# A change to a kernel

A Trainium2 kernel in raw Bass. Each change is traced through the code before it is run; then its result is given, and at the end why.

## The inputs

From the reference program:

~~~python
kernel_name = 'mk_macaron_d4_jaxref_r8_7e680e'
~~~

The reference program's inputs, by name, type and shape:

~~~text
L0_attn_x: float32 [4, 1024, 128]
L0_attn_Wq: float32 [128, 128]
L0_attn_Wk: float32 [128, 128]
L0_attn_Wv: float32 [128, 128]
L0_attn_Wfc: float32 [128, 128]
L0_ffn_router_w: float32 [8, 128]
L0_ffn_w1: float32 [8, 512, 128]
L0_ffn_b1: float32 [8, 512]
L0_ffn_w2: float32 [8, 128, 512]
L0_ffn_b2: float32 [8, 128]
L1_attn_w_qkv: float32 [128, 384]
L1_attn_w_out: float32 [128, 128]
L1_attn_b_out: float32 [128]
L1_ffn_w_gate: int32 [384, 128]
L1_ffn_w_up: int32 [384, 128]
L1_ffn_w_down: int32 [128, 384]
L2_attn_Wq: float32 [128, 128]
L2_attn_bq: float32 [128]
L2_attn_Wk: float32 [128, 128]
L2_attn_bk: float32 [128]
L2_attn_Wv: float32 [128, 128]
L2_attn_bv: float32 [128]
L2_attn_gamma: float32 []
L2_ffn_router_w: float32 [128, 8]
L2_ffn_router_b: float32 [8]
L2_ffn_w1: float32 [8, 128, 512]
L2_ffn_b1: float32 [8, 512]
L2_ffn_w2: float32 [8, 512, 128]
L2_ffn_b2: float32 [8, 128]
L3_attn_time_maa_x: float32 [128]
L3_attn_time_maa_w: float32 [128]
L3_attn_time_maa_k: float32 [128]
L3_attn_time_maa_v: float32 [128]
L3_attn_time_maa_r: float32 [128]
L3_attn_time_maa_g: float32 [128]
L3_attn_time_maa_w1: float32 [128, 160]
L3_attn_time_maa_w2: float32 [5, 32, 128]
L3_attn_time_decay: float32 [128]
L3_attn_time_decay_w1: float32 [128, 64]
L3_attn_time_decay_w2: float32 [64, 128]
L3_attn_time_faaaa: float32 [16, 8]
L3_attn_W_r: float32 [128, 128]
L3_attn_W_k: float32 [128, 128]
L3_attn_W_v: float32 [128, 128]
L3_attn_W_g: float32 [128, 128]
L3_attn_W_o: float32 [128, 128]
L3_attn_ln_gamma: float32 [128]
L3_attn_ln_beta: float32 [128]
L3_ffn_W_r: float32 [128, 128]
L3_ffn_W_k: float32 [128, 128]
L3_ffn_W_v: float32 [128, 128]
L3_ffn_mu_r: float32 [128]
L3_ffn_mu_k: float32 [128]
~~~

## The kernel

This version passes the check below. Parts that the changes do not touch are left out, as marked.

~~~python
from contextlib import ExitStack
import numpy as np
import concourse.bass as bass
import concourse.mybir as mybir
F32 = mybir.dt.float32
BF16 = mybir.dt.bfloat16
I32 = mybir.dt.int32
U32 = mybir.dt.uint32
ALU = mybir.AluOpType
ACT = mybir.ActivationFunctionType
AX = mybir.AxisListType
P = 128
B, S, D = 4, 1024, 128
T = B * S
CH = 512
TPC = CH // P
NCH = T // CH
E = 8
# ... lines 19 to 23 left out
TOPK = 2
# ... lines 25 to 32 left out
def need(eng, sem, count):
    if isinstance(count, int) and count <= 0:
        return
    eng.wait_ge(sem, count)
# ... lines 37 to 41 left out
    def __init__(self, eng, sem, start):
        self.eng, self.sem, self.count = eng, sem, start
# ... lines 44 to 48 left out
class Scope(ExitStack):
    stale = []
    def __init__(self, nc):
        super().__init__()
        self.nc, self.sems = nc, []
        self.callback(self.leave)
    def leave(self):
        Scope.stale = Scope.stale + self.sems
    def sem(self, name):
        self.sems.append(self.nc.alloc_semaphore(name))
        return self.sems[-1]
    def block(self):
        if Scope.stale:
            self.nc.clear_and_free_semaphores(Scope.stale)
            Scope.stale = []
        return self.enter_context(self.nc.Block(no_gpsimd_drain=True))
class Net:
    pass
def open_net(nc, st, ins):
    n = Net()
    n.ins = ins
    def sb(name, shape, dt=F32):
        return st.enter_context(nc.sbuf_tensor(name, shape, dt))
    n.x = sb("x", [P, T])
    n.xnT = [sb("xnT0", [P, T]), sb("xnT1", [P, T])]
    n.pos = sb("pos", [P, NTT * TOPK], U32)
# ... lines 75 to 92 left out
    n.bank = [st.enter_context(nc.psum_tensor(f"bank{i}", [P, 512], F32)) for i in range(8)]
# ... lines 94 to 96 left out
    n.L1_wqk = sb("L1_wqk", [P, 4, D])
    n.L1_wv, n.L1_wout, n.L1_bout = sb("L1_wv", [P, D]), sb("L1_wout", [P, D]), sb("L1_bout", [P, D])
# ... lines 99 to 108 left out
class Norm:
    def __init__(self, nc, st, net, tag, dest, route, across=False, settled=False, joint=False, deep=False):
        self.across, self.settled, self.joint = across, settled, joint
        def sb(name, shape, dt=F32):
            return st.enter_context(nc.sbuf_tensor(f"{tag}_norm_{name}", shape, dt))
        def sem(name):
            return st.sem(f"{tag}_norm_{name}")
        self.nc, self.net, self.dest, self.route = nc, net, dest, route
        self.moments = sb("moments", [P, TPC, 6])
        self.depth = 2 if deep else 1
# ... lines 119 to 135 left out
        self.turned, self.kept, self.x_whole = sem("turned"), sem("kept"), sem("x_whole")
# ... lines 137 to 201 left out
    def spread(self, act, c):
        nc = self.nc
        act.wait_ge(self.shift_ready, c + 1)
        if self.route:
            need(act, self.turned, c - XRING + 1)
            need(act, self.scattered[c % XRING], 16 * TPC * TOPK * (c // XRING))
        elif not self.settled:
            need(act, self.turned, c - self.depth + 1)
        x, rows = self.view(self.net.x, c), self.turned_rows(c)
        for i in range(TPC):
            ins = nc.scalar.activation(rows[:, i, :], x[:, i, :], ACT.Identity, bias=self.small(self.shifts, c)[:, i:i + 1],
                                       scale=self.rstd_at(c)[:, i:i + 1])
        ins.then_inc(self.xn_ready, 1)
# ... lines 215 to 219 left out
        ins = self.nc.scalar.activation(rows[:, i, :], x[:, i, :], ACT.Identity,
                                        bias=self.small(self.shifts, c)[:, i:i + 1],
                                        scale=self.rstd_at(c)[:, i:i + 1])
# ... lines 223 to 240 left out
        src = self.rbank[:, 0:TPC * E].rearrange("p (t e) -> p t e", e=E)
# ... lines 242 to 273 left out
        pos = self.view(self.net.pos, c, TOPK)
# ... lines 275 to 292 left out
        nc, net = self.nc, self.net
# ... lines 294 to 393 left out
        nc, net = self.nc, self.net
# ... lines 395 to 413 left out
    def keep(self, act, c, spread=True):
# ... lines 415 to 439 left out
    def all_act(self, act, c):
        self.keep(act, c)
# ... lines 442 to 446 left out
def every_round(body, tail=None):
# ... lines 448 to 451 left out
def deep_rounds(body, tail):
    for c in range(NCH):
        body(c, min(c, 2))
    tail(NCH - 1)
# ... lines 456 to 458 left out
def is_last(c, count=NCH):
    return isinstance(c, int) and c == count - 1
# ... lines 461 to 463 left out
    def __init__(self, rw=None, rb=None):
        self.rw, self.rb = rw, rb
def expert_weights(net, layer):
    ins = net.ins
    return [(net.w1, ins[layer + "_w1"]), (net.bs, ins[layer + "_bs"]), (net.w2, ins[layer + "_w2"])]
def load_stage(nc, net, router):
    ins = net.ins
    with Scope(nc) as st:
        norm = Norm(nc, st, net, "ln0", net.xnT[0], True, joint=True)
# ... lines 473 to 475 left out
        set_up, zeros_set, cleared = st.sem("constants_set"), st.sem("zeros_set"), st.sem("rows_cleared")
# ... lines 477 to 489 left out
        block = st.block()
# ... lines 491 to 513 left out
        def _(act):
            act.wait_ge(first_loaded, 16 * len(first))
            act.wait_ge(zeros_set, 1)
            act.dma_start(net.xs_rows.rearrange("(e r) d -> r e d", e=E)[0:P], zeros[:]).then_inc(cleared, 16)
            steps(lambda c, depth: norm.keep(act, c), lambda c: None)
# ... lines 519 to 526 left out
            def body(c, depth):
                if depth == 0:
                    norm.rstd_first(pool)
                else:
                    norm.rstd_and_grow(pool, c)
                if depth > 1:
                    norm.scatter(pool, c - 2)
# ... lines 534 to 545 left out
            def body(c, depth):
                if depth > 0:
                    norm.logits(pe, c - 1, router.rw)
                norm.turn(pe, c)
                if depth > 0:
                    norm.rank(pe, c - 1)
# ... lines 552 to 559 left out
            def body(c, depth):
                if depth > 1:
                    norm.place(dve, c - 2)
                dve.wait_ge(x_loaded[c], 16)
                norm.stats(dve, c)
                if depth > 0:
                    norm.pick(dve, c - 1, router.rb)
                norm.apply(dve, c)
                if depth > 0:
                    norm.weigh(dve, c - 1)
# ... lines 570 to 579 left out
def moe_stage(nc, net, tag, layer, func, dest):
    with Scope(nc) as st:
        norm = Norm(nc, st, net, tag, dest, False) if dest is not None else None
        part = Part(nc, st, tag)
        RING, WRING, YRING = 6, 3, 6
# ... lines 585 to 592 left out
        stored = [part.sem(f"y_stored{n}") for n in range(YRING)]
# ... lines 594 to 601 left out
        block = st.block()
# ... lines 603 to 678 left out
        def _(pool):
            for i in range(SLOTS):
                pool.wait_ge(y_kept, i + 1)
                nc.gpsimd.indirect_dma_start(
                    out=net.y_rows, out_offset=bass.IndirectOffsetOnAxis(ap=to_row[:, i % YRING:i % YRING + 1], axis=0),
                    in_=ys[:, i % YRING, :], in_offset=None).then_inc(stored[i % YRING], 16)
            for c in range(NCH if norm else 0):
                norm.rstd_pow(pool, c)
        @block.vector
        def _(dve):
# ... lines 689 to 717 left out
            at = {}
# ... lines 719 to 745 left out
H = 16
HD = D // H
class Part:
    def __init__(self, nc, st, tag):
        self.nc, self.st, self.tag = nc, st, tag
    def sb(self, name, shape, dt=F32):
        return self.st.enter_context(self.nc.sbuf_tensor(f"{self.tag}_{name}", shape, dt))
    def sem(self, name):
        return self.st.sem(f"{self.tag}_{name}")
class Returned:
    BUFS = 3
    def __init__(self, nc, st, net, tag, dest, bank, across=False):
        self.nc, self.net = nc, net
        part = Part(nc, st, tag + "_in")
        self.norm = Norm(nc, st, net, tag + "_in", dest, False, across=across, deep=True)
        self.norm.tbank = bank
        self.kept = self.norm.kept
        self.y = part.sb("y_back", [P, self.BUFS, TPC * TOPK * D])
        self.fetched = [part.sem(f"y_fetched{n}") for n in range(self.BUFS)]
        self.summed, self.combined = part.sem("summed"), part.sem("combined")
    def pairs(self, c):
        return self.y[:, c % self.BUFS, :].rearrange("p (t k d) -> p k t d", t=TPC, k=TOPK)
    def fetch(self, sp, c):
        rows = self.net.y_rows[0:Y_SPARE, :].rearrange("(t p k) d -> p t (k d)", p=P, k=TOPK)
        need(sp, self.combined, c - self.BUFS + 1)
        sp.dma_start(self.y[:, c % self.BUFS, :].rearrange("p (t r) -> p t r", t=TPC),
                     self.norm.view3(rows, c)).then_inc(self.fetched[c % self.BUFS], 16)
# ... lines 773 to 783 left out
def head_mix_stage(nc, net, tag, src, dest, router):
    with Scope(nc) as st:
        norm = Norm(nc, st, net, tag, dest, True)
        part = Part(nc, st, tag)
# ... lines 788 to 799 left out
        block = st.block()
# ... lines 801 to 870 left out
        def _(act):
            def keep(n):
                at = D if is_summed(n) else 2 * D
                act.wait_ge(qkv_ready, n + 1)
                need(act, mixed, n - KV + 1)
                nc.scalar.activation(kv[:, n % KV, :], qkv_bank[n % 2][:, at:at + 2 * D], ACT.Copy).then_inc(kv_kept, 1)
# ... lines 877 to 884 left out
            def keep_mix(c):
                need(act, y_ready, c)
                act.wait_ge(mix_turned, c + 1)
                nc.scalar.activation(mixT[:], y_bank[:], ACT.Copy).then_inc(mixT_kept, 1)
# ... lines 889 to 936 left out
        def _(dve):
            STEPS = 3
            chain = Chain(dve, own, 0)
            def times_keys(n):
                dve.wait_ge(kv_kept, n + 1)
                need(dve, s_ready, n - QK + 1)
                at = D if is_summed(n) else 0
# ... lines 944 to 948 left out
            def below_top(n):
# ... lines 950 to 955 left out
                nc.vector.tensor_tensor(grid(logit[:, n % 2, :], H), s, bcast(grid(top[:, n % 2, :], 1), [P, H, H]),
                                        ALU.subtract).then_inc(logit_ready, 1)
# ... lines 958 to 978 left out
            def add(c):
                x = net.x[:, c * CH:(c + 1) * CH]
                dve.wait_ge(y_ready, c + 1)
                nc.vector.tensor_tensor(x, x, y_bank[:], ALU.add).then_inc(y_added, 1)
                dve.wait_ge(y_added, c + 1)
            for n in range(-3, NTT):
                c, i = divmod(n, TPC)
                after = i if c > 0 else None
                if after == 3:
                    norm.pick(dve, c - 1, router.rb)
# ... lines 989 to 1012 left out
            norm.all_dve(dve, NCH - 1, router.rb)
            norm.table(dve)
# ... lines 1015 to 1027 stand in the diff
        gu_ready, silu_ready, h_ready, y_ready, y_added = (
            part.sem(k) for k in ("gate_up_ready", "silu_ready", "h_ready", "y_ready", "y_added"))
        block = st.block()
        @block.sync
# ... lines 1032 to 1041 stand in the diff
        def _(pe):
            def gate_up(c, j):
                if front and j == 0:
                    pe.wait_ge(front.kept, c + 1)
                for w, banks in ((net.L1_wg, (0, 1, 0)), (net.L1_wu, (2, 3, 2))):
                    need(pe, h_ready, c * HC + (1 if j == 2 else 0))
                    ins = nc.tensor.matmul(net.bank[banks[j]][:], w[:, j * P:(j + 1) * P],
                                           src[:, bass.ds(c * CH, CH)], start=True, stop=True)
                ins.then_inc(gu_ready, 1)
# ... lines 1051 to 1079 stand in the diff
                front.norm.turn(pe, 0)
            gate_up(0, 0)
# ... lines 1082 to 1084 left out
            deep_rounds(body, tail)
        @block.scalar
        def _(act):
            def silu(c, j):
                need(act, h_ready, c * HC + j - 1)
                act.wait_ge(gu_ready, c * HC + j + 1)
# ... lines 1091 to 1109 stand in the diff
                front.pair_sum(pool, 0)
                front.norm.rstd_pow(pool, 0)
                front.pair_sum(pool, 1)
# ... lines 1113 to 1125 stand in the diff
            norm.rstd_and_grow(pool, 1)
            for c in range(2, NCH):
# ... lines 1128 to 1136 left out
        def _(dve):
            def mult(c, j):
                need(dve, y_ready, c)
                dve.wait_ge(silu_ready, c * HC + j + 1)
                nc.vector.tensor_tensor(hs[:, j, :], sg[:, j % 2, :], net.bank[(2, 3, 2)[j]][:],
                                        ALU.mult).then_inc(h_ready, 1)
            def add(c):
                x = net.x[:, bass.ds(c * CH, CH)]
                dve.wait_ge(y_ready, c + 1)
                nc.vector.scalar_tensor_tensor(x, net.bank[4][:], 0.5, x, ALU.mult, ALU.add).then_inc(y_added, 1)
                dve.wait_ge(y_added, c + 1)
# ... lines 1148 to 1154 stand in the diff
                    norm.weigh(dve, c - 2)
# ... lines 1156 to 1170 stand in the diff
                    powers.squares(dve)
                    powers.raise_bit(dve, 0)
                if powers and c > 0:
                    powers.raise_bit(dve, c)
            def tail(c):
# ... lines 1176 to 1182 stand in the diff
                    norm.weigh(dve, c)
                    norm.place(dve, c)
                    norm.table(dve)
# ... lines 1186 to 1189 left out
            deep_rounds(body, tail)
HPB = S // CH
TPB = S // P
NPART = 3
# ... lines 1194 to 1196 left out
KROWS = NS * HD
GROUP_ROWS = P // 2
QRING = 4
HRING = 2 * QRING
LEAD = 3
MROWS = 3
VCOL = 32
HEADS_SUMMED = 3
SUM_COLS = HEADS_SUMMED * (HD + 1)
def slot(t, h, start, rows):
    at = (h % 2) * GROUP_ROWS + start
    return t[at:at + rows, h // 2 % QRING, :]
NLOADS = len(Q_RUNS) + len(K_RUNS)
def load_head(net, sp, q_parts, k_parts, b, h):
    for parts, t, runs in ((q_parts, net.Q, Q_RUNS), (k_parts, net.K, K_RUNS)):
        for at, count, p, step in runs:
# ... lines 1213 to 1311 stand in the diff
        norm = Norm(nc, st, net, tag, dest, False)
        part = Part(nc, st, tag)
        RING = 5
        PAIRS = TPB // 2
        AHEAD = H - 2
# ... lines 1317 to 1319 left out
        pT = part.sb("pT", [P, RING, S])
        mx = part.sb("mx", [P, 2, TPB, HPB])
# ... lines 1322 to 1327 left out
        pv_sel = part.sb("pv_sel", [P, HPB * SUM_COLS])
        o = part.sb("o", [P, 2, TPB, D])
        oT = part.sb("oT", [P, S])
        loaded = net.heads_loaded
        m_rows = [part.sem(f"m_rows{n}") for n in range(2)]
        experts = part.sem("experts_loaded")
        (sel_loaded, v_clear, v_ready, a_ready, a_used, nm_ready, nm_turned, m_ready, s_ready, exp_ready, pv_step, sums_kept,
         gathered, o_ready, round_step, rem_step, over_step, o_turned, oT_kept, y_ready, y_added) = (part.sem(k) for k in (
             "sel_loaded", "v_clear", "v_ready", "a_ready", "a_used", "nm_ready", "nm_turned", "m_ready", "s_ready",
# ... lines 1337 to 1340 left out
        norm.tbank = y_bank = small_bank
        nm_rows = small_bank[0:TPB, 0:P]
        gather_bank = small_bank[:, P:P + TPC * HPB * SUM_COLS]
        block = st.block()
# ... lines 1345 to 1350 left out
        def closes(h):
            g, at, size = span(h)
# ... lines 1353 to 1371 left out
        def _(sp):
            def rows(b, h):
                sp.wait_ge(m_ready, b * H + h + 1)
                for n in range(MROWS):
                    dst = slot(net.Q, h, KROWS + n, 1).rearrange("r (a t) -> r a t", t=P)
                    sp.dma_start(dst, mparts[:, h % 2, n, :]).then_inc(m_rows[h % 2], 16)
            def body(b):
                for h in range(H):
                    rows(b, h)
                    fetched = ahead(b, h + HRING - 1)
                    if fetched:
                        need(sp, s_ready, (b * H + h) * TPB * HPB)
                        load_head(net, sp, q_parts, k_parts, *fetched)
            sp.dma_start(pv_sel[:], net.ins["pv_sel"]).then_inc(sel_loaded, 16)
            weights = expert_weights(net, "L2")
            for dst, w in weights:
                sp.dma_start(dst[:], w).then_inc(experts, 16)
            every_sequence(body)
            sp.wait_ge(experts, 16 * len(weights))
            for n in range(HRING):
                sp.wait_ge(loaded[n], 16 * NLOADS * B * H // HRING)
            for n in range(2):
                sp.wait_ge(m_rows[n], 16 * MROWS * B * H // 2)
        @block.tensor
        def _(pe):
            def big(b, h, qt, hf):
                if qt == 0 and hf == 0:
                    pe.wait_ge(loaded[h % HRING], (b * (H // HRING) + h // HRING + 1) * 16 * NLOADS)
                n = ((b * H + h) * TPB + qt) * HPB + hf
                need(pe, a_used, n - 2)
                nc.tensor.matmul(a_bank[n % 3][:], slot(net.Q, h, 0, KROWS)[:, qt * P:(qt + 1) * P],
                                 slot(net.K, h, 0, KROWS)[:, hf * CH:(hf + 1) * CH], start=True, stop=True).then_inc(a_ready, 1)
# ... lines 1404 to 1417 left out
            def pv(b, h, pair):
                if pair == 0:
                    pe.wait_ge(v_ready, b * H + h + 1)
                    need(pe, sums_kept, closed(b * H + h - 1))
                pe.wait_ge(exp_ready, ((b * H + h) * TPB + 2 * pair + 2) * HPB)
                for odd in range(2):
                    kt = 2 * pair + odd
                    for hf in range(HPB):
                        at = (odd * HPB + hf) * VCOL
# ... lines 1427 to 1431 left out
            def gather(b, h):
# ... lines 1433 to 1440 left out
                W = HPB * SUM_COLS
# ... lines 1442 to 1471 left out
            def body(b):
# ... lines 1473 to 1479 left out
                for h in range(H):
                    fetched, last, turned = ahead(b, h + LEAD), before(b, h), ahead(b, h + 1)
# ... lines 1482 to 1506 left out
        def _(act):
# ... lines 1508 to 1539 left out
            def body(b):
# ... lines 1541 to 1543 left out
                for h in range(H):
                    last, turned = before(b, h), ahead(b, h + 1)
# ... lines 1546 to 1559 left out
        def _(pool):
# ... lines 1561 to 1573 left out
            def body(b):
# ... lines 1575 to 1582 left out
                for h in range(H):
                    turned, copied = ahead(b, h + 1), ahead(b, h + AHEAD)
# ... lines 1585 to 1594 left out
        def _(dve):
# ... lines 1596 to 1605 left out
            def over(b, h):
                g, at, size = span(h)
# ... lines 1608 to 1661 left out
class Powers:
    def __init__(self, nc, net, part):
        self.nc, self.net = nc, net
        self.gamma = part.sb("gamma", [P, NEXP])
        self.bits, self.nbits = part.sb("bits", [P, NEXP, PW]), part.sb("nbits", [P, NEXP, PW])
        self.causal, self.factor = part.sb("causal", [P, P]), part.sb("factor", [P, PW])
        self.loaded, self.step = part.sem("power_loads"), part.sem("power_step")
    def load(self, sp):
        ins = self.net.ins
        for t, src in ((self.bits[:], ins["bits"]), (self.nbits[:], ins["nbits"]), (self.causal[:], ins["causal"]),
                       (self.gamma[:, 0:1], ins["gamma"].partition_broadcast(P))):
# ... lines 1673 to 1695 left out
def decay_stage(nc, net, tag, src, dest, router):
    with Scope(nc) as st:
        norm = Norm(nc, st, net, tag, dest, True, across=True, joint=True)
        part = Part(nc, st, tag)
# ... lines 1700 to 1703 left out
        v1, state = part.sb("v1", [P, 2, B, W1]), part.sb("state", [P, 2, B, W1])
        den, rden, y = part.sb("den", [P, B]), part.sb("rden", [P, B]), part.sb("y", [P, B, D])
        set_up, qk_ready, kv_ready, qk_kept, kv_biased, weighted, a_ready, at_ready = (
            part.sem(k) for k in ("set_up", "qk_ready", "kv_ready", "qk_kept", "kv_biased", "weighted", "a_ready", "at_ready"))
# ... lines 1708 to 1712 left out
        block = st.block()
# ... lines 1714 to 1888 left out
def rwkv_ffn_stage(nc, net, tag, src, dest, weights, out=None):
    with Scope(nc) as st:
        norm = Norm(nc, st, net, tag, dest, False) if dest is not None else None
        part = Part(nc, st, tag)
        front = Returned(nc, st, net, tag, src, net.bank[5]) if norm else None
        kr, kk, sig, gated = (part.sb(k, [P, 2, CH]) for k in ("k_relu", "k_square", "sigmoid", "gated"))
        late = part.sb("first_tile_late", [P, 2, P])
        late_clear, late_kept, folded, k_ready, r_ready, acted, squared, y_ready, y_added, x_whole, stored = (
            part.sem(k) for k in ("late_clear", "late_kept", "folded", "k_ready", "r_ready", "acted", "squared", "y_ready",
                                  "y_added", "x_whole_here", "stored"))
        k_bank, r_bank, y_bank = (net.bank[0], net.bank[3]), (net.bank[1], net.bank[4]), (net.bank[2], net.bank[7])
        k_now, k_old, r_now, r_old = weights.k_now, weights.k_old, weights.r_now, weights.r_old
        block = st.block()
        @block.sync
        def _(sp):
            if front:
                for c in range(NCH):
                    front.fetch(sp, c)
                weights.load(sp)
            else:
                dst = out.rearrange("(t p) d -> p t d", p=P)
                x = net.x[:].rearrange("p (t d) -> p t d", d=D)
                for c in range(NCH):
                    sp.wait_ge(x_whole, c + 1)
                    sp.dma_start(dst[:, c * TPC:(c + 1) * TPC], x[:, c * TPC:(c + 1) * TPC]).then_inc(stored, 16)
                sp.wait_ge(stored, 16 * NCH)
# ... lines 1915 to 1934 left out
            def values(c):
                pe.wait_ge(squared, c + 1)
                need(pe, y_added, c - 1)
                for i in range(TPC):
                    t = slice(i * P, (i + 1) * P)
                    ins = nc.tensor.matmul(y_bank[c % 2][:, t], kk[:, c % 2, t], net.L3_fv[:], start=True, stop=True)
                ins.then_inc(y_ready, 1)
# ... lines 1942 to 1986 left out
        def _(pool):
            nc.gpsimd.memset(late[:], 0.0).then_inc(late_clear, 1)
            if front:
                front.pair_sum(pool, 0)
                front.pair_sum(pool, 1)
                for c in range(-2, NCH + 1):
                    if c + 2 < NCH:
                        front.norm.rstd_pow(pool, c + 2)
                    if 0 <= c - 1:
                        norm.rstd_pow(pool, c - 1)
                    if c + 4 < NCH:
                        front.pair_sum(pool, c + 4)
# ... lines 1999 to 2035 left out
NMIX = 5
# ... lines 2037 to 2039 left out
class TimeMixWeights:
    def __init__(self, nc, net, part):
        self.net = net
# ... lines 2043 to 2059 left out
def time_mix_stage(nc, net, tag, src, dest, weights):
    with Scope(nc) as st:
        norm = Norm(nc, st, net, tag, dest, False)
        part = Part(nc, st, tag)
        W, K, V, R, G = range(NMIX)
# ... lines 2065 to 2072 left out
        S_t = part.sb("S", [P, HD, CH + 1])
# ... lines 2074 to 2082 left out
        k_ready, r_ready, v_ready, g_ready = (part.sem(f"{k}_ready") for k in "krvg")
        k_kept, r_kept, v_kept, g_kept = (part.sem(f"{k}_kept") for k in "krvg")
# ... lines 2085 to 2095 left out
        block = st.block()
# ... lines 2097 to 2202 left out
        def _(act):
# ... lines 2204 to 2220 left out
            def keep(c, dst, bank, ready, kept):
                act.wait_ge(ready, c + 1)
                nc.scalar.activation(dst[:], bank[:], ACT.Copy).then_inc(kept, 1)
# ... lines 2224 to 2273 left out
        def _(pool):
            nc.gpsimd.memset(gn_eps[:], GN_EPS).then_inc(setup, 1)
            for c in range(NCH):
                pool.wait_ge(r_kept, c + 1)
                for j in range(HD):
                    if j == 5 and c > 0:
                        norm.rstd_pow(pool, c - 1)
                    need(pool, y_acc, scans(c, j) - 3)
                    pool.wait_ge(scanned, scans(c, j) + 1)
                    nc.gpsimd.tensor_tensor(rs[:, j % 4, :], rT[:], S_t[:, j, 0:CH], ALU.mult).then_inc(rs_ready, 1)
            norm.rstd_pow(pool, NCH - 1)
        @block.vector
        def _(dve):
# ... lines 2287 to 2309 left out
            def add_bonus(c):
                dve.wait_ge(v_kept, c + 1)
# ... lines 2312 to 2353 left out
            for c in range(NCH):
# ... lines 2355 to 2358 left out
                mix(c, K)
# ... lines 2360 to 2380 left out
            normalize(c)
            gated(c)
# ... lines 2383 to 2397 stand in the diff
def build(nc, ins, out):
    with Scope(nc) as st:
# ... lines 2400 to 2406 stand in the diff
        load_stage(nc, net, l0)
        src, dest = net.xnT
# ... lines 2409 to 2416 stand in the diff
                  lambda s, d: moe_stage(nc, net, "ffn2b", "L2", ACT.Relu, None),
                  lambda s, d: rwkv_ffn_stage(nc, net, "ffn3a", s, d, last),
                  lambda s, d: time_mix_stage(nc, net, "mix3", s, d, last),
                  lambda s, d: rwkv_ffn_stage(nc, net, "ffn3b", s, None, last, out),
# ... lines 2421 to 2426 stand in the diff
                last = TimeMixWeights(nc, net, Part(nc, st.enter_context(Scope(nc)), "mix3"))
            stage(src, dest)
            src, dest = dest, src
    nc.clear_and_free_semaphores(Scope.stale)
    Scope.stale = []
    nc.all_engine_barrier()
def lay_out(inputs):
    g = {k: np.asarray(v) for k, v in inputs.items()}
    a = {"x": g["L0_attn_x"].reshape(T, D)}
# ... lines 2436 to 2441 left out
    a["L0_rw"] = rows(g["L0_ffn_router_w"].T)
# ... lines 2443 to 2446 left out
    by_dim = np.arange(D).reshape(H, HD).T.reshape(-1)
    wq, wk, wv = (g["L0_attn_W" + k].T for k in "qkv")
    a["L0_wqkv"] = np.concatenate([wq[:, by_dim], wv, wk[:, by_dim], wv[:, by_dim]], axis=1)
    a["L0_wfc"] = g["L0_attn_Wfc"].T
    a["L1_wg"] = g["L1_ffn_w_gate"].T
    a["L1_wu"] = g["L1_ffn_w_up"].T
# ... lines 2453 to 2455 left out
    turned = (np.arange(H)[:, None] * HD + half[None, :]).reshape(-1)
# ... lines 2457 to 2492 left out
    a["cos"] = np.tile(np.repeat(np.cos(angles), 2, axis=1).T, (H, 1))
    a["sin"] = np.tile(np.repeat(np.sin(angles), 2, axis=1).T * sign[:, None], (H, 1))
# ... lines 2495 to 2510 left out
    arrays, ins = {}, {}
    for name, a in lay_out(inputs).items():
        arrays[f"in_{name}"] = np.ascontiguousarray(a)
        ins[name] = nc.dram_tensor(f"in_{name}", list(a.shape), mybir.dt.from_np(a.dtype), kind="ExternalInput").ap()
# ... lines 2515 to 2518 left out
~~~

## The check

Each version is built for the chip and then run in the instruction-level simulator with its race detector on. The run must end, and the outputs must be finite and agree with the reference within bounds. A version can fail by a data race, a semaphore race, a deadlock, NaN or inf, wrong values, a read of memory that it has not written, or a refusal by the build. The simulator fills memory that was never written with NaN and refuses most reads of bytes that still belong to an earlier tile.

## Change 1, to the kernel above

~~~diff
--- before.py
+++ after.py
@@ -1015,13 +1015,14 @@
 HID = 384
 HC = HID // P
 QSCALE = float(np.float32(1.0 / 127.0))
-def swiglu_stage(nc, net, tag, src, dest, router, preload=(), after_experts=False):
+def swiglu_stage(nc, net, tag, src, dest, router, preload=(), after_experts=False, heads=None):
     with Scope(nc) as st:
         norm = Norm(nc, st, net, tag, dest, router is not None, joint=router is not None)
         router = router or Router()
         part = Part(nc, st, tag)
         powers = Powers(nc, net, part) if norm.route else None
         front = Returned(nc, st, net, tag, src, net.bank[5]) if after_experts else None
+        rotary = Rotary(nc, st, net, tag + "_rope", dest, norm.kept, *heads) if heads else None
         preloaded = part.sem("preloaded") if preload else None
         sg = part.sb("silu", [P, 2, CH])
         hs = part.sb("hs", [P, HC, CH])
@@ -1032,10 +1033,20 @@
         def _(sp):
             if powers:
                 powers.load(sp)
-            for c in range(NCH if front else 0):
+            for c in range(3 if front else 0):
                 front.fetch(sp, c)
             for t, w in preload:
                 sp.dma_start(t[:], w).then_inc(preloaded, 16)
+            for c in range(3, NCH if front else 0):
+                front.fetch(sp, c)
+                if rotary and c >= 6:
+                    rotary.store(sp, c - 6)
+                    rotary.first_heads(sp, c - 6)
+            if rotary:
+                for r in range(2, NCH):
+                    rotary.store(sp, r)
+                    rotary.first_heads(sp, r)
+                rotary.all_stored(sp)
             if preload:
                 sp.wait_ge(preloaded, 16 * len(preload))
         @block.tensor
@@ -1051,29 +1062,53 @@
             def down(c):
                 pe.wait_ge(h_ready, (c + 1) * HC)
                 need(pe, y_added, c)
+                if rotary:
+                    need(pe, rotary.v_kept, c - 1)
                 for i in range(TPC):
                     for j in range(HC):
                         ins = nc.tensor.matmul(net.bank[4][:, i * P:(i + 1) * P], hs[:, j, i * P:(i + 1) * P],
                                                net.L1_wd[:, j, :], start=(j == 0), stop=(j == HC - 1))
                 ins.then_inc(y_ready, 1)
             def body(c, depth):
+                turning = rotary and depth > 1
+                if turning:
+                    pe.wait_ge(y_added, c)
+                    rotary.values(pe, c - 2)
                 gate_up(c, 2)
+                if turning:
+                    rotary.product(pe, c - 2, 0)
                 if depth > 0:
                     norm.turn(pe, c - 1)
                 if depth > 1 and norm.route:
                     norm.rank(pe, c - 2)
                 down(c)
+                if turning:
+                    rotary.product(pe, c - 2, 1)
                 if depth > 0 and norm.route:
                     norm.logits(pe, c - 1, router.rw)
                 if not is_last(c):
                     gate_up(c + 1, 0)
+                if turning:
+                    rotary.product(pe, c - 2, 2)
+                if not is_last(c):
                     gate_up(c + 1, 1)
+                if turning:
+                    rotary.product(pe, c - 2, 3)
                 if front and c + 2 < NCH:
                     front.norm.turn(pe, c + 2)
             def tail(c):
                 if norm.route:
                     norm.rank(pe, c - 1)
+                if rotary:
+                    pe.wait_ge(y_added, NCH)
+                    rotary.values(pe, c - 1)
+                    for n in range(4):
+                        rotary.product(pe, c - 1, n)
                 norm.all_pe(pe, c, router.rw)
+                if rotary:
+                    rotary.values(pe, c)
+                    for n in range(4):
+                        rotary.product(pe, c, n)
                 if norm.route:
                     norm.count(pe)
             if front:
@@ -1091,19 +1126,52 @@
                 nc.scalar.activation(sg[:, j % 2, :], net.bank[(0, 1, 0)[j]][:], ACT.Silu).then_inc(silu_ready, 1)
             def body(c, depth):
                 silu(c, 0)
+                if rotary and c >= 2:
+                    rotary.keep_values(act, c - 2)
                 silu(c, 1)
+                if rotary and c >= 3:
+                    rotary.round(act, c - 3, "k", 0)
                 if front and c + 1 < NCH:
                     front.norm.keep(act, c + 1, spread=False)
                 silu(c, 2)
+                if rotary and c >= 3:
+                    rotary.round(act, c - 3, "q", 1)
                 if depth > 0:
                     norm.keep(act, c - 1)
+                if rotary and c >= 3:
+                    rotary.round(act, c - 3, "q", 2)
+                    rotary.round(act, c - 3, "k", 1)
                 if front and c + 2 < NCH:
                     front.norm.spread(act, c + 2)
+                if rotary and c >= 2:
+                    rotary.round(act, c - 2, "q", 0)
+                if rotary and c >= 3:
+                    rotary.round(act, c - 3, "k", 2)
+            def tail(c):
+                if not rotary:
+                    norm.all_act(act, c)
+                    return
+                rotary.round(act, c - 2, "k", 0)
+                norm.spread(act, c)
+                rotary.keep_values(act, c - 1)
+                rotary.round(act, c - 2, "q", 1)
+                norm.keep(act, c, spread=False)
+                rotary.round(act, c - 2, "k", 1)
+                rotary.round(act, c - 2, "q", 2)
+                rotary.keep_values(act, c)
+                rotary.round(act, c - 2, "k", 2)
+                for r in (c - 1, c):
+                    rotary.round(act, r, "q", 0)
+                    rotary.round(act, r, "k", 0)
+                    rotary.round(act, r, "q", 1)
+                    rotary.round(act, r, "q", 2)
+                    rotary.round(act, r, "k", 1)
+                    rotary.round(act, r, "k", 2)
             if front:
                 front.norm.spread(act, 0)
                 front.norm.keep(act, 0, spread=False)
                 front.norm.spread(act, 1)
-            deep_rounds(body, lambda c: norm.all_act(act, c))
+            deep_rounds(body, tail)
         @block.gpsimd
         def _(pool):
             if front:
@@ -1113,13 +1181,22 @@
                 front.norm.rstd_pow(pool, 1)
                 front.pair_sum(pool, 2)
                 front.pair_sum(pool, 3)
+            if rotary:
+                rotary.clear(pool)
             if not norm.route:
                 for c in range(NCH):
                     if c + 2 < NCH:
                         front.norm.rstd_pow(pool, c + 2)
+                    if rotary and c >= 3:
+                        rotary.remainder(pool, c - 3, "k", 1)
                     norm.rstd_pow(pool, c)
+                    if rotary and c >= 3:
+                        rotary.remainder(pool, c - 3, "k", 2)
                     if c + 4 < NCH:
                         front.pair_sum(pool, c + 4)
+                for r in range(NCH - 3, NCH if rotary else 0):
+                    rotary.remainder(pool, r, "k", 1)
+                    rotary.remainder(pool, r, "k", 2)
                 return
             norm.set_joint(pool)
             norm.rstd_first(pool)
@@ -1148,7 +1225,10 @@
             def body(c, depth):
                 before, gates = depth > 0, depth > 1 and norm.route
                 coming = front and c + 2 < NCH
+                turning, ending = rotary and c >= 2, rotary and c >= 3
                 mult(c, 0)
+                if ending:
+                    rotary.times_sin(dve, c - 3, "k")
                 if coming:
                     front.combine(dve, c + 2)
                 if gates:
@@ -1156,15 +1236,27 @@
                 mult(c, 1)
                 if before:
                     norm.apply(dve, c - 1)
+                if ending:
+                    rotary.remainder(dve, c - 3, "q", 1)
                 if coming:
                     front.stats(dve, c + 2)
+                if turning:
+                    if c == 2:
+                        dve.wait_ge(preloaded, 16 * len(preload))
+                    rotary.times_cos(dve, c - 2, "q")
                 mult(c, 2)
                 if gates:
                     norm.place(dve, c - 2)
                 if coming:
                     front.norm.apply(dve, c + 2)
+                if ending:
+                    rotary.remainder(dve, c - 3, "q", 2)
                 add(c)
+                if turning:
+                    rotary.times_sin(dve, c - 2, "q")
                 norm.stats(dve, c)
+                if turning:
+                    rotary.times_cos(dve, c - 2, "k")
                 if before and norm.route:
                     norm.pick(dve, c - 1, router.rb)
                 if powers and c == 1:
@@ -1176,7 +1268,24 @@
                 if norm.route:
                     norm.weigh(dve, c - 1)
                     powers.mask(dve)
+                if rotary:
+                    rotary.times_sin(dve, c - 2, "k")
                 norm.apply(dve, c)
+                if rotary:
+                    rotary.remainder(dve, c - 2, "q", 1)
+                    rotary.times_cos(dve, c - 1, "q")
+                    rotary.remainder(dve, c - 2, "q", 2)
+                    rotary.times_sin(dve, c - 1, "q")
+                    rotary.times_cos(dve, c - 1, "k")
+                    rotary.times_sin(dve, c - 1, "k")
+                    rotary.remainder(dve, c - 1, "q", 1)
+                    rotary.times_cos(dve, c, "q")
+                    rotary.remainder(dve, c - 1, "q", 2)
+                    rotary.times_sin(dve, c, "q")
+                    rotary.times_cos(dve, c, "k")
+                    rotary.times_sin(dve, c, "k")
+                    rotary.remainder(dve, c, "q", 1)
+                    rotary.remainder(dve, c, "q", 2)
                 if norm.route:
                     norm.place(dve, c - 1)
                     norm.pick(dve, c, router.rb)
@@ -1213,99 +1322,91 @@
             rows = parts[p:p + (count if step else 1), h * HD:(h + 1) * HD, b * S:(b + 1) * S]
             sp.dma_start(slot(t, h, at * HD, count * HD),
                          rows if step else rows.broadcast_to([count, HD, S])).then_inc(net.heads_loaded[h % HRING], 16)
-def rope_stage(nc, net, tag, src, q_parts, k_parts):
-    with Scope(nc) as st:
+class Rotary:
+    LAG = 2
+    def __init__(self, nc, st, net, tag, src, src_kept, q_parts, k_parts):
+        self.nc, self.net, self.src, self.src_kept = nc, net, src, src_kept
+        self.dst = {"q": q_parts, "k": k_parts}
         part = Part(nc, st, tag)
-        cos, sin = net.cos, net.sin
-        rot = {w: part.sb(f"{w}_cos", [P, CH]) for w in "qk"}
-        rot2 = {w: part.sb(f"{w}_sin", [P, CH]) for w in "qk"}
-        full = {w: part.sb(f"{w}_full", [P, NPART, CH]) for w in "qk"}
-        split = {w: part.sb(f"{w}_parts", [P, 2, NPART, CH], BF16) for w in "qk"}
-        set_up, heads_clear, qk_ready, v_ready, turned = (
-            part.sem(k) for k in ("set_up", "heads_clear", "qk_ready", "v_ready", "turned"))
-        part_in = {w: part.sem(f"{w}_part_in") for w in "qk"}
-        part_out = {w: part.sem(f"{w}_part_out") for w in "qk"}
-        v_kept = part.sem("v_kept")
-        stored = [part.sem(f"parts_stored{hf}") for hf in range(HPB)]
-        block = st.block()
-        def batches(eng, body):
-            for c in range(NCH):
-                body(c, c // HPB, c % HPB)
-        @block.sync
-        def _(sp):
-            def body(c, b, hf):
-                for p in range(NPART):
-                    for w, dst in (("q", q_parts), ("k", k_parts)):
-                        sp.wait_ge(part_out[w], c * NPART + p + 1)
-                        sp.dma_start(dst[p, :, c * CH:(c + 1) * CH], split[w][:, hf, p, :]).then_inc(stored[hf], 16)
-                if c == HPB - 1:
-                    for n in range(HPB):
-                        sp.wait_ge(stored[n], 16 * 2 * NPART)
-                    sp.wait_ge(heads_clear, 1)
-                if c >= HPB - 1 and c - HPB + 1 < HRING - 1:
-                    load_head(net, sp, q_parts, k_parts, 0, c - HPB + 1)
-            batches(sp, body)
-            for hf in range(HPB):
-                sp.wait_ge(stored[hf], 16 * 2 * NPART * B)
-        @block.tensor
-        def _(pe):
-            def body(c, b, hf):
-                xc = src[:, c * CH:(c + 1) * CH]
-                for n in range(4):
-                    need(pe, turned, 2 * (c - 1) + n // 2 + 1)
-                    nc.tensor.matmul(net.bank[n][:], net.L1_wqk[:, n, :], xc, start=True, stop=True).then_inc(qk_ready, 1)
-                need(pe, v_kept, c)
-                for i in range(TPC):
-                    t = slice(i * P, (i + 1) * P)
-                    ins = nc.tensor.matmul(net.bank[4][:, t], xc[:, t], net.L1_wv[:], start=True, stop=True)
-                ins.then_inc(v_ready, 1)
-            batches(pe, body)
-        @block.scalar
-        def _(act):
-            def body(c, b, hf):
-                need(act, stored[hf], 16 * 2 * NPART * b)
-                for p in range(NPART):
-                    for w in "qk":
-                        act.wait_ge(part_in[w], c * NPART + p + 1)
-                        nc.scalar.activation(split[w][:, hf, p, :], full[w][:, p, :], ACT.Copy).then_inc(part_out[w], 1)
-                    if p == 0:
-                        if c == 0:
-                            act.wait_ge(set_up, 1)
-                        act.wait_ge(v_ready, c + 1)
-                        v = net.v1[:].rearrange("p t (h e) -> p t h e", e=HD + 1)[:, c * TPC:(c + 1) * TPC, :, 0:HD]
-                        nc.scalar.activation(v, net.bank[4][:].rearrange("p (t h d) -> p t h d", h=H, d=HD),
-                                             ACT.Copy).then_inc(v_kept, 1)
-            batches(act, body)
-        def rest(eng, c, w, p, hf):
-            eng.wait_ge(part_in[w], c * NPART + p)
-            eng.wait_ge(part_out[w], c * NPART + p)
-        @block.gpsimd
-        def _(pool):
-            nc.gpsimd.memset(net.v1[:], 1.0).then_inc(set_up, 1)
-            nc.gpsimd.memset(net.K[:], 1.0)
-            nc.gpsimd.memset(net.Q[:], 0.0).then_inc(heads_clear, 1)
-            def body(c, b, hf):
-                for p in range(1, NPART):
-                    rest(pool, c, "k", p, hf)
-                    nc.gpsimd.tensor_tensor(full["k"][:, p, :], full["k"][:, p - 1, :], split["k"][:, hf, p - 1, :],
-                                            ALU.subtract).then_inc(part_in["k"], 1)
-            batches(pool, body)
-        @block.vector
-        def _(dve):
-            def body(c, b, hf):
-                pos = slice(hf * CH, (hf + 1) * CH)
-                for n, w in enumerate("qk"):
-                    dve.wait_ge(qk_ready, 4 * c + 2 * n + 2)
-                    nc.vector.tensor_tensor(rot[w][:], net.bank[2 * n][:], cos[:, pos], ALU.mult)
-                    nc.vector.tensor_tensor(rot2[w][:], net.bank[2 * n + 1][:], sin[:, pos], ALU.mult).then_inc(turned, 1)
-                    need(dve, part_out[w], NPART * c)
-                    dve.wait_ge(turned, 2 * c + n + 1)
-                    nc.vector.tensor_tensor(full[w][:, 0, :], rot[w][:], rot2[w][:], ALU.add).then_inc(part_in[w], 1)
-                for p in range(1, NPART):
-                    rest(dve, c, "q", p, hf)
-                    nc.vector.tensor_tensor(full["q"][:, p, :], full["q"][:, p - 1, :], split["q"][:, hf, p - 1, :],
-                                            ALU.subtract).then_inc(part_in["q"], 1)
-            batches(dve, body)
+        self.rot = {w: part.sb(f"{w}_cos", [P, CH]) for w in "qk"}
+        self.rot2 = {w: part.sb(f"{w}_sin", [P, CH]) for w in "qk"}
+        self.full = {w: part.sb(f"{w}_full", [P, CH]) for w in "qk"}
+        self.split = {w: part.sb(f"{w}_parts", [P, 2, NPART, CH], BF16) for w in "qk"}
+        self.set_up, self.heads_clear, self.qk_ready, self.v_ready, self.v_kept, self.turned = (
+            part.sem(k) for k in ("set_up", "heads_clear", "qk_ready", "v_ready", "v_kept", "turned"))
+        self.part_in = {w: part.sem(f"{w}_part_in") for w in "qk"}
+        self.part_out = {w: part.sem(f"{w}_part_out") for w in "qk"}
+        self.stored = [part.sem(f"parts_stored{hf}") for hf in range(HPB)]
+    def bank(self, r, n):
+        return self.net.bank[7 if r < NCH - self.LAG else n]
+    def product(self, pe, r, n):
+        pe.wait_ge(self.src_kept, r + 1)
+        need(pe, self.turned, 4 * r + n)
+        self.nc.tensor.matmul(self.bank(r, n)[:], self.net.L1_wqk[:, n, :], self.src[:, r * CH:(r + 1) * CH],
+                              start=True, stop=True).then_inc(self.qk_ready, 1)
+    def values(self, pe, r):
+        pe.wait_ge(self.src_kept, r + 1)
+        need(pe, self.v_kept, r)
+        for i in range(TPC):
+            ins = self.nc.tensor.matmul(self.net.bank[4][:, i * P:(i + 1) * P],
+                                        self.src[:, r * CH + i * P:r * CH + (i + 1) * P], self.net.L1_wv[:],
+                                        start=True, stop=True)
+        ins.then_inc(self.v_ready, 1)
+    def keep_values(self, act, r):
+        if r == 0:
+            act.wait_ge(self.set_up, 1)
+        act.wait_ge(self.v_ready, r + 1)
+        v = self.net.v1[:].rearrange("p t (h e) -> p t h e", e=HD + 1)[:, r * TPC:(r + 1) * TPC, :, 0:HD]
+        self.nc.scalar.activation(v, self.net.bank[4][:].rearrange("p (t h d) -> p t h d", h=H, d=HD),
+                                  ACT.Copy).then_inc(self.v_kept, 1)
+    def round(self, act, r, w, p):
+        act.wait_ge(self.part_in[w], r * NPART + p + 1)
+        if p == 0:
+            need(act, self.stored[r % HPB], 16 * 2 * NPART * (r // HPB))
+        self.nc.scalar.activation(self.split[w][:, r % HPB, p, :], self.full[w][:],
+                                  ACT.Copy).then_inc(self.part_out[w], 1)
+    def clear(self, pool):
+        nc, net = self.nc, self.net
+        nc.gpsimd.memset(net.v1[:], 1.0).then_inc(self.set_up, 1)
+        nc.gpsimd.memset(net.K[:], 1.0)
+        nc.gpsimd.memset(net.Q[:], 0.0).then_inc(self.heads_clear, 1)
+    def remainder(self, eng, r, w, p):
+        engine = self.nc.gpsimd if w == "k" else self.nc.vector
+        eng.wait_ge(self.part_in[w], r * NPART + p)
+        eng.wait_ge(self.part_out[w], r * NPART + p)
+        engine.tensor_tensor(self.full[w][:], self.full[w][:], self.split[w][:, r % HPB, p - 1, :],
+                             ALU.subtract).then_inc(self.part_in[w], 1)
+    def times_cos(self, dve, r, w):
+        n = 2 * "qk".index(w)
+        at = (r % HPB) * CH
+        dve.wait_ge(self.qk_ready, 4 * r + n + 1)
+        self.nc.vector.tensor_tensor(self.rot[w][:], self.bank(r, n)[:], self.net.cos[:, at:at + CH],
+                                     ALU.mult).then_inc(self.turned, 1)
+    def times_sin(self, dve, r, w):
+        n = 2 * "qk".index(w) + 1
+        at = (r % HPB) * CH
+        dve.wait_ge(self.qk_ready, 4 * r + n + 1)
+        self.nc.vector.tensor_tensor(self.rot2[w][:], self.bank(r, n)[:], self.net.sin[:, at:at + CH],
+                                     ALU.mult).then_inc(self.turned, 1)
+        need(dve, self.part_out[w], NPART * r)
+        dve.wait_ge(self.turned, 4 * r + n + 1)
+        self.nc.vector.tensor_tensor(self.full[w][:], self.rot[w][:], self.rot2[w][:],
+                                     ALU.add).then_inc(self.part_in[w], 1)
+    def store(self, sp, r):
+        for w, p in (("q", 0), ("k", 0), ("q", 1), ("q", 2), ("k", 1), ("k", 2)):
+            sp.wait_ge(self.part_out[w], r * NPART + p + 1)
+            sp.dma_start(self.dst[w][p, :, r * CH:(r + 1) * CH],
+                         self.split[w][:, r % HPB, p, :]).then_inc(self.stored[r % HPB], 16)
+    def first_heads(self, sp, r):
+        if r == HPB - 1:
+            for n in range(HPB):
+                sp.wait_ge(self.stored[n], 16 * 2 * NPART)
+            sp.wait_ge(self.heads_clear, 1)
+        if r >= HPB - 1 and r - HPB + 1 < HRING - 1:
+            load_head(self.net, sp, self.dst["q"], self.dst["k"], 0, r - HPB + 1)
+    def all_stored(self, sp):
+        for n in range(HPB):
+            sp.wait_ge(self.stored[n], 16 * 2 * NPART * B)
 def attention_stage(nc, net, tag, dest, q_parts, k_parts, router):
     with Scope(nc) as st:
         assert router is None
@@ -2383,15 +2484,13 @@
             add(c)
             stats(c)
             norm.apply(dve, c)
-def rotary_attention(nc, net, tag, src, dest, router):
-    with Scope(nc) as st:
-        part = Part(nc, st, tag)
-        q_parts, k_parts = (nc.dram_tensor(f"{tag}_{w}_parts", [NPART, P, T], BF16, kind="Internal").ap() for w in "qk")
-        net.heads_loaded = [part.sem(f"heads_loaded{n}") for n in range(HRING)]
-        net.v1 = part.sb("v1", [P, T // P, H * (HD + 1)])
-        net.Q, net.K = part.sb("Q", [P, QRING, S], BF16), part.sb("K", [P, QRING, S], BF16)
-        rope_stage(nc, net, tag + "_rope", src, q_parts, k_parts)
-        attention_stage(nc, net, tag, dest, q_parts, k_parts, router)
+def rotated_heads(nc, net, tag, st):
+    part = Part(nc, st, tag)
+    net.q_parts, net.k_parts = (nc.dram_tensor(f"{tag}_{w}_parts", [NPART, P, T], BF16, kind="Internal").ap() for w in "qk")
+    net.heads_loaded = [part.sem(f"heads_loaded{n}") for n in range(HRING)]
+    net.v1 = part.sb("v1", [P, T // P, H * (HD + 1)])
+    net.Q, net.K = part.sb("Q", [P, QRING, S], BF16), part.sb("K", [P, QRING, S], BF16)
+    return net.q_parts, net.k_parts
 def rotary_tables(nc, net, st):
     net.cos, net.sin = (st.enter_context(nc.sbuf_tensor(k, [P, S], F32)) for k in ("cos", "sin"))
     return (net.cos, net.ins["cos"]), (net.sin, net.ins["sin"])
@@ -2400,7 +2499,7 @@
         net = open_net(nc, st, ins)
         l0 = Router(net.L0_rw, None)
         l2 = Router(net.L2_rw, net.L2_rb)
-        experts, tables = ExitStack(), ExitStack()
+        experts, tables, turned = ExitStack(), ExitStack(), Scope(nc)
         net.w1 = experts.enter_context(nc.sbuf_tensor("w1", [P, E, FF], F32))
         net.bs = experts.enter_context(nc.sbuf_tensor("bs", [P, E, BCOLS], F32))
         net.w2 = experts.enter_context(nc.sbuf_tensor("w2", [P, E, FC, D], F32))
@@ -2409,8 +2508,9 @@
         stages = [lambda s, d: moe_stage(nc, net, "ffn0a", "L0", ACT.Gelu, d),
                   lambda s, d: head_mix_stage(nc, net, "mix0", s, d, l0),
                   lambda s, d: moe_stage(nc, net, "ffn0b", "L0", ACT.Gelu, None),
-                  lambda s, d: swiglu_stage(nc, net, "ffn1a", s, d, None, rotary_tables(nc, net, tables), True),
-                  lambda s, d: rotary_attention(nc, net, "attn1", s, d, None),
+                  lambda s, d: swiglu_stage(nc, net, "ffn1a", s, d, None, rotary_tables(nc, net, tables), True,
+                                            rotated_heads(nc, net, "attn1", turned)),
+                  lambda s, d: attention_stage(nc, net, "attn1", d, net.q_parts, net.k_parts, None),
                   lambda s, d: swiglu_stage(nc, net, "ffn1b", s, d, l2),
                   lambda s, d: moe_stage(nc, net, "ffn2a", "L2", ACT.Relu, d),
                   lambda s, d: decay_stage(nc, net, "decay2", s, d, l2),
@@ -2421,6 +2521,7 @@
                   ]
         for n, stage in enumerate(stages[:STAGES]):
             if n == 5:
+                turned.close()
                 tables.close()
             if n == 9:
                 experts.close()
~~~

### Trace

1. Hunks in order.
 - `swiglu_stage` gains `heads` and builds a `Rotary` on `dest` and `norm.kept`: rot, rot2, full, split, and its semaphores.
 - Sync: fetches are split around the preloads, and `store`, `first_heads`, `all_stored` are added.
 - PE: `values` uses bank 4. `product` uses bank 7 for r<6 and banks 0..3 for r=6,7. The tail is extended.
 - ACT: `keep_values` and `round` are interleaved, with a new tail.
 - Pool: clears v1, K, Q and does the k remainders.
 - DVE: cos/sin multiplies, q remainders, new tail.
 - `rope_stage` becomes `Rotary`. `full` shrinks to one slot, `turned` now counts 4 per round, and PSUM banks are chosen by r.
 - `rotary_attention` becomes `rotated_heads`, whose buffers live in scope `turned`, closed at n == 5 before `tables`.

2. Do the moved inputs exist in time? `L1_wqk` and `L1_wv` are not loaded in the printed sync code of either the old rope stage or ffn1a, so their load precedes ffn1a. cos and sin: two DMAs raise `preloaded` to 32, and DVE waits for `16 * len(preload)` at c == 2, before `times_cos(0, "q")`. v1: `keep_values(0)` waits `set_up`. Q and K: `first_heads(1)` waits `heads_clear`, whose increment is on the Q memset; the K memset ahead of it carries none. That pair is carried over textually, and `heads_clear` comes long before r == 1. No new fault appears here.

3. Lifetimes: tables is entered before `turned` (argument order), and they close in reverse. v1 is 32*144*4 = 18432 B, Q and K 8192 B each, Rotary 24576 B. The total needs widths from lines left out, so no space sum can be formed. The attention call takes `net.q_parts` after the ffn1a lambda sets it. Its dest is the other xnT, and it reads no src.

4. Bank 7, serial use: `product(r,n)` waits `turned` >= 4r+n. DVE raises it in the order cos q, sin q, cos k, sin k, to 4r+1..4r+4. For r=0, product 1 waits 1, which is the cos q read of product 0. Each write therefore follows the previous read. At r=6, bank n was last read by silu/mult of c=7, closed by `pe.wait_ge(y_added, NCH)`.

5. Bank 4: at c=2 PE waits y_added 2, then writes values(0); `down(2)` waits `v_kept` 1. Middle trip c=5: values(3) after y_added 5, down(5) needs v_kept 4. Both readers are ordered.

6. `full` in place: `round` waits part_in 3r+p+1, `remainder` waits part_out 3r+p, and the next `times_sin` needs part_out 3r before the add. For split, `round` p=0 waits stored[r%2] >= 96*(r//2). For r=2 that is 96, the six DMAs of store(0), and store(2) cannot add before round(2,q,0). The reuse is ordered.

7. Does the sync queue stall the body? fetch(7) stands behind store(0), which needs round(0,k,2), the last ACT statement at c=3. pair_sum(7) stands last in Pool's c=3, after remainder(0,k,2). ACT needs nothing later from Pool in that trip, so it moves on. Final count: stored[hf] = 4*6*16 = 384 = `16 * 2 * NPART * B`.

8. Body at c=5, for a cycle. DVE sin k(2) needs product(2,3), at the end of PE c=4, and part_out k 6, at the end of ACT c=4. PE product(3,0) needs turned 12, that same sin k. PE then turns norm chunk 4, and ACT `norm.keep(4)` follows. DVE rem(2,q,2) needs round(2,q,1), which stands before that keep. DVE sin q(3) adds after part_out q 9, round(2,q,2), after keep(4), whose turn stood right behind product(3,0). PE does not need sin q(3) before that turn. The body runs.

9. Last body, c=7: ACT ends with round(5,q,0) (part_out q = 16) and round(4,k,2) (part_out k = 15). PE has issued product(5,3) and turn(6). DVE has issued cos k(5), so turned = 23.

10. Tail, c=7, in three queues:
 - PE: values(6), product(6,0..3), then `norm.all_pe(pe, c, router.rw)`.
 - ACT: round(5,k,0), spread(7), keep_values(6), round(5,q,1), `norm.keep(act, c, spread=False)`, round(5,k,1), round(5,q,2).
 - DVE: sin k(5), apply(7), rem(5,q,1), cos q(6), rem(5,q,2), sin q(6), cos k(6).
 Where is chunk 7 turned? The body turns `c - 1`, up to 6, so only `all_pe(7)` can do it, and it stands behind product(6,3).

11. Run them. sin k(5) raises turned to 24, so product(6,0) goes. DVE rem(5,q,1) has part_out 16, so part_in q = 17; cos q(6) raises turned to 25 and product(6,1) goes. ACT round(5,q,1) raises part_out q to 17, so rem(5,q,2) runs and part_in q = 18. sin q(6) multiplies first, with `.then_inc(self.turned, 1)`, giving 26, so product(6,2) also goes. Then `need(dve, self.part_out[w], NPART * r)` asks for 18 and the value is 17.

12. Who supplies the 18th? round(5,"q",2), placed in ACT after `norm.keep(act, c, spread=False)`. Keep copies the transposed chunk out of the turn bank, so it must wait for PE's turn of chunk 7. Its body (415-439) is left out, as is `all_pe`, but `kept` for a chunk means nothing before its turn, and `values(7)` waits kept 8 after `all_pe`. PE is at product(6,3), which does `need(pe, self.turned, 4 * r + n)` = 27. The 27th increment is cos k(6), behind the stalled add of sin q(6) on DVE.

13. The ring: DVE (part_out q 18) waits for ACT, stopped in keep(7); ACT waits for PE's turn(7), behind product(6,3); PE waits for turned 27 from DVE. Could another increment help? `turned` of Rotary is raised only by DVE, part_out q only by ACT rounds. Pool's remainder(5,k,1) touches only k. No timing changes the queue order; the Trainium skill says ScalarE and VectorE queues are strict FIFO and PE matmuls keep program order, so the ring stands on every schedule.

14. Remaining places: `keep_values(7)` and rounds 6 and 7 come after the ring and are never reached. Sync would stop at store(5), waiting part_out q 18.

15. Weighing: the memory orderings traced close by counts, and space and the semaphore total cannot be formed. The tail ring is certain, given only that keep(7) needs its own turn. The forecast is a hang in ffn1a's tail.

Verdict before the run: it deadlocks (chance of passing: 5 in 100).

### Result

The version deadlocked.

~~~text
DeadlockException: Deadlock detected!
simulate(): machine quiescent with 15 timeline(s) still parked — deadlock:
  Core 0: DVE waits for ACT, ACT waits for PE, PE waits for DVE.
  Core 0: DVE is stuck at I-18343 (EventSemaphore, just before kernel.py:1393): ffn1a_rope_q_part_out (Sem164) is 17 and must be >= 18. ACT I-17719 (Activation, kernel.py:1366) would add 1, but comes 2 instructions after I-17715, where ACT is stuck; 6 more instructions would add to it.
  Core 0: ACT is stuck at I-17715 (Activation, kernel.py:426): ffn1a_norm_turned (Sem112) is 7 and must be >= 8. PE I-17411 (Matmult, kernel.py:384) would add 1, but co
~~~

## Trying a fix

Steps 10 to 13 found this ring: `ffn1a_rope_q_part_out` at 17 of 18 stops DVE, `ffn1a_norm_turned` at 7 of 8 stops ACT; the message is cut in PE's part. The repair must issue `round(5, "q", 2)` before `keep(7)`; only ACT's order needs changing.

~~~diff
--- before.py
+++ after.py
@@ -1156,7 +1156,7 @@
                 rotary.keep_values(act, c - 1)
                 rotary.round(act, c - 2, "q", 1)
+                rotary.round(act, c - 2, "q", 2)
                 norm.keep(act, c, spread=False)
                 rotary.round(act, c - 2, "k", 1)
-                rotary.round(act, c - 2, "q", 2)
                 rotary.keep_values(act, c)
                 rotary.round(act, c - 2, "k", 2)
~~~

`round(5, "q", 2)` needs only part_in q 18, from a remainder behind `cos q(6)` and product(6,0), neither of which needs turn(7). It raises part_out q to 18; `cos k(6)` then gives 27, product(6,3) issues and turn(7) follows. `sin k(6)` multiplies before waiting for part_out k 18, and rounds 6 and 7 close by counts. Allocation already got through the build. The risk is a race or wrong value in the attention stage, not yet simulated. Chance of passing: 85 in 100.

The patched version passed the check.

The run confirms that the ring is gone and that no race or wrong value follows in later stages; the patched version was not run on a chip. It cures the fault. `keep(7)` now stands behind a q round that waits for DVE's remainder, and that remainder does not depend on turn(7). "The repair must issue" is too strong: `norm.all_pe` ahead of product(6,3) would also open the ring, though that rests on the left-out body of `all_pe`.

## Why change 1 failed

Queues that run in order finish only if no wait can be met only by an instruction queued behind another wait that depends, directly or through other queues, on the first being met. The Trainium skill's TensorE page says matmuls start and complete in program order, and calls ScalarE and VectorE strict FIFO. Before the change, the rotary products had a stage of their own after the host's last turn. A chip would hang too (not run): the waits are in the program.

The trace in hindsight. The forecast was right and its cause is the reported one. Steps 10 to 13 decided it and hold. Step 12 rested on the left-out bodies of `keep` and `all_pe`; the message settles that keep(7) waits for a PE matmul. Step 2's placing of the `L1_wqk` and `L1_wv` loads rested on unprinted lines, and step 3 could form no space total. The patched version leaves both as they were and passed. Step 8's claim that the body runs is borne out: the stall came only in the tail.

To carry over. When work from a later stage is interleaved into several in-order engine queues, run a middle trip and the tail by hand and write down each queue's next wait. Check that no hand-off of the host stage, here the last turn, stands behind an instruction whose semaphore wait needs work that another queue holds behind its own wait for that same hand-off.
